# A change to a kernel

A Trainium2 kernel in Tile for eight cores. Each change is traced through the code before it is run; then its result is given, and at the end why.

## The inputs

From the reference program:

~~~python
kernel_name = 'mk_seq_preln_d1_jaxref_r2_2a0788'
~~~

The reference program's inputs, by name, type and shape, before any split over the cores:

~~~text
L0_attn_x: bfloat16 [4, 2048, 512]
L0_attn_Wq: bfloat16 [512, 1024]
L0_attn_Wk: bfloat16 [512, 1024]
L0_attn_Wv: bfloat16 [512, 1024]
L0_attn_Wo: bfloat16 [1024, 512]
L0_attn_Wa: bfloat16 [512, 16]
L0_attn_ba: bfloat16 [16]
L0_ffn_CB: bfloat16 [512, 512]
L0_ffn_SCB: bfloat16 [512]
L0_ffn_bias: bfloat16 [512]
~~~

## The kernel

This version passes the check below.

~~~python
from contextlib import ExitStack
import ml_dtypes
import numpy as np
from concourse import bass, mybir
from concourse.libnrt import PhysicalAddress, get_dma_mask_from_physical, logical_to_physical_core_id
BF = mybir.dt.bfloat16
F16 = mybir.dt.float16
F32 = mybir.dt.float32
AF = mybir.ActivationFunctionType
OP = mybir.AluOpType
ENG = mybir.EngineType
P = 128
D = 512
H = 16
NC = 8
BIG = 60000.0
GROUPS = [(c, c + 1) for c in range(NC)]
def input_shard_spec():
    return {"L0_attn_x": (("core_a", "core_b"), "hbm", None)}
def _peer(arm, r):
    lg = arm.logical - arm.logical % 8 + r
    ph = logical_to_physical_core_id(lg, arm.node_id_4, trn_type="TRN2")
    return ph, PhysicalAddress.from_phys(ph, node_id=arm.node_id_4)
def _popcount(m):
    return bin(m).count("1")
def _consts():
    t = np.arange(P)
    rh = np.zeros((96, H, P), np.float32)
    for b in range(H):
        rh[b, b, :] = -1
        rh[16 + b, b, :] = -1
    rh[32, :, :] = 1
    for m in range(1, 64):
        rh[32 + m, :, :] = ((t % 64) < m)[None, :]
    lh = np.zeros((64, 2, P), np.float32)
    lh[0, 0, 64:] = -BIG
    for m in range(1, 64):
        lh[m, 0, m] = -BIG
        lh[m, 1, 64 + m] = -BIG
    lh = np.repeat(lh[:, :, None, :], NC, axis=2)
    return rh.reshape(96, H * P).astype(np.float16), lh.reshape(64, 2 * NC * P).astype(np.float16)
def kernel(tc, ins, outs):
    nc = tc.nc
    x_d = ins["L0_attn_x"][0]
    out = outs[0].rearrange("b (h n) d -> (b h) n d", h=2)
    t_np = np.arange(P)
    every = nc.dram_tensor("gathered", [8, NC * P, D], BF)
    e_d = nc.dram_tensor("exp_l", [H, NC * P], BF)
    diag_d = nc.dram_tensor("diag_l", [NC, 2, H, H, P], F16)
    rh_n, lh_n = _consts()
    with ExitStack() as es:
        pool = lambda name, bufs=1, **k: es.enter_context(tc.sbuf_pool(name=name, bufs=bufs, **k))
        cst = pool("cst")
        keep = pool("keep")
        sm = pool("small", 4)
        work = pool("work", 2)
        ps = es.enter_context(tc.psum_pool(name="ps", bufs=1))
        mmt = lambda shape, dt=F32: ps.tile(shape, dt, name="mm", bufs=4)
        bigt = lambda: ps.tile([P, 2, 512], F32, name="big", bufs=2)
        nc.scalar.preload_act_table_set("natural_log_exp_and_others")
        xs = keep.tile([P, NC, D], BF, name="xs")
        xv = x_d.rearrange("(c p) d -> p c d", p=P)
        t8k = lambda shape: work.tile(shape, BF, name="t8k", bufs=6)
        t1k = lambda shape: work.tile(shape, BF, name="t1k", bufs=5)
        t4k = lambda shape, dt=BF: work.tile(shape, dt, name="t4k", bufs=9)
        wk = t8k([P, 4, 1024])
        wq = t8k([P, 4, 1024])
        wv = t8k([P, 4, 1024])
        cbf = t4k([P, 4, D])
        wview = {k: ins[k].rearrange("(o p) n -> p o n", p=P) for k in ("L0_attn_Wq", "L0_attn_Wk", "L0_attn_Wv", "L0_attn_Wo")}
        def wload(t, name, half):
            s = slice(half * 512, half * 512 + 512)
            nc.sync.dma_start(out=t[:, :, s], in_=wview[name][:, :, s])
        nc.sync.dma_start(out=xs[:, 0, :], in_=xv[:, 0, :])
        nc.sync.dma_start(out=xs[:, 1:3, :], in_=xv[:, 1:3, :])
        wload(wv, "L0_attn_Wv", 0)
        nc.sync.dma_start(out=xs[:, 3:5, :], in_=xv[:, 3:5, :])
        nc.sync.dma_start(out=xs[:, 5:8, :], in_=xv[:, 5:8, :])
        wload(wv, "L0_attn_Wv", 1)
        rh = [keep.tile([P, H, P], F16, name="rh%d" % k) for k in range(3)]
        for half in range(2):
            wload(wq, "L0_attn_Wq", half)
        for half in range(2):
            wload(wk, "L0_attn_Wk", half)
        scb = cst.tile([P, 4], BF, name="scb")
        nc.sync.dma_start(out=scb[:], in_=ins["L0_ffn_SCB"].rearrange("(o p) -> p o", p=P))
        nc.sync.dma_start(
            out=diag_d[:].rearrange("c k b e i -> (c k b) (e i)"),
            in_=nc.inline_tensor(np.zeros((1, H * P), np.float16), "c_zero")[0].partition_broadcast(2 * NC * H),
        )
        lh = keep.tile([P, 2, NC, P], F16, name="lh")
        nc.sync.dma_start(
            out=lh[64:128].rearrange("p a c j -> p (a c j)"), in_=nc.inline_tensor(lh_n, "c_lh")[:]
        )
        rh_c = nc.inline_tensor(rh_n, "c_rh")
        for k in range(3):
            nc.sync.dma_start(out=rh[k][32:128].rearrange("p h i -> p (h i)"), in_=rh_c[:])
        bias = cst.tile([P, D], BF, name="bias")
        nc.sync.dma_start(out=bias[:], in_=ins["L0_ffn_bias"][:].partition_broadcast(P))
        nc.sync.dma_start(out=cbf[:], in_=ins["L0_ffn_CB"].rearrange("(o p) k -> p o k", p=P))
        ident = cst.tile([P, P], BF, name="ident")
        nc.scalar.dma_start(out=ident[:], in_=nc.inline_tensor(np.eye(P, dtype=ml_dtypes.bfloat16), "c_ident")[:])
        wa = keep.tile([P, 4, H], BF, name="wa")
        nc.scalar.dma_start(out=wa[:], in_=ins["L0_attn_Wa"].rearrange("(o p) n -> p o n", p=P))
        ba2 = cst.tile([P, H], BF, name="ba2")
        nc.scalar.dma_start(out=ba2[:], in_=ins["L0_attn_ba"][:].partition_broadcast(P))
        tri = cst.tile([P, P], F16, name="tri")
        nc.scalar.dma_start(
            out=tri[:], in_=nc.inline_tensor((t_np[:, None] <= t_np[None, :]).astype(np.float16), "c_tri")[:]
        )
        ones = cst.tile([P, P], F16, name="ones")
        nc.gpsimd.memset(ones[:], 1.0)
        eps_ln = cst.tile([P, 1], F32, name="eps_ln")
        nc.gpsimd.memset(eps_ln[:], 1e-5)
        one_c = cst.tile([P, 1], F32, name="one_c")
        nc.gpsimd.memset(one_c[:], 1.0)
        gat = keep.tile([P, 7, D], BF, name="gat")
        sin = keep.tile([P, 8, 65], F32, name="sin")
        nc.gpsimd.memset(sin[:], 0.0)
        v1 = keep.tile([P, NC, H, 65], BF, name="v1")
        nc.gpsimd.memset(v1[:, :, :, 64:65], 1.0)
        sl = keep.tile([P, NC - 1, 8, 65], BF, name="sl")
        cc = es.enter_context(
            tc.collective(replica_groups=[list(range(8))], shared_outs=[sin[:], every[:], gat[:]], sems=1 + len(GROUPS))
        )
        xnt = keep.tile([P, 4, NC * P], BF, name="xnt")
        ktok, kpair = {}, [None]
        kt = keep.tile([P, 8, NC * P], BF, name="kt")
        cbt = keep.tile([P, 4, D], BF, name="cbt")
        w_all = keep.tile([P, NC, H], F32, name="w_all")
        dpair = keep.tile([P, NC, 8], F32, name="dpair")
        ppair = keep.tile([P, NC, 8], F32, name="ppair")
        fin = xs
        es.enter_context(tc.manual_schedule(engines={ENG.PE}))
        def layernorm(src, dst, tag):
            st = sm.tile([P, 6], F32, name="st_" + tag)
            nc.vector.bn_stats(st[:], src)
            mv = sm.tile([P, 2], F32, name="mv_" + tag)
            nc.vector.bn_aggr(mv[:], st[:])
            lv = sm.tile([P, 1], F32, name="lv_" + tag)
            nc.scalar.activation(lv[:], mv[:, 1:2], AF.Ln, bias=eps_ln[:])
            rs = sm.tile([P, 1], F32, name="rs_" + tag)
            nc.scalar.activation(rs[:], lv[:], AF.Exp, scale=-0.5)
            nc.vector.tensor_scalar(dst, src, mv[:, 0:1], rs[:], OP.subtract, OP.mult)
        last_dve = [None]
        def elu1(dst, src):
            e = t1k([P, D])
            nc.scalar.activation(e[:], src, AF.Exp)
            nc.vector.tensor_scalar(e[:], e[:], 1.0, None, OP.min)
            last_dve[0] = nc.vector.scalar_tensor_tensor(dst, src, 1.0, e[:], OP.add, OP.max)
        junk = mmt([P, D])
        for _ in range(40):
            nc.tensor.matmul(junk[:, 0:P], ones[:], ones[:], start=True, stop=True)
        gate = bigt()[:].rearrange("p a n -> p (a n)")
        xn_t = {}
        def stage_ln(c):
            xn_t[c] = t1k([P, D])
            layernorm(xs[:, c, :], xn_t[c][:], "a")
        def stage_t(c):
            tp = mmt([P, 4, P], BF)
            for o in range(4):
                nc.tensor.transpose(tp[:, o, :], xn_t[c][:, o * P : o * P + P], ident[:])
            nc.scalar.copy(xnt[:, :, c * P : c * P + P], tp[:])
        def stage_gate(c):
            for o in range(4):
                nc.tensor.matmul(
                    gate[:, c * H : c * H + H], xnt[:, o, c * P : c * P + P], wa[:, o, :], start=o == 0, stop=o == 3
                )
        def project(w, c, half):
            p = mmt([P, D])
            for o in range(4):
                nc.tensor.matmul(
                    p[:], xnt[:, o, c * P : c * P + P], w[:, o, half * 512 : half * 512 + 512], start=o == 0, stop=o == 3
                )
            return p
        def stage_k(c, half):
            p = project(wk, c, half)
            if half == 0:
                if c % 2 == 0:
                    kpair[0] = t4k([P, 2, 1024])
                ktok[c] = kpair[0][:, c % 2]
            elu1(ktok[c][:, half * 512 : half * 512 + 512], p[:])
        def stage_kt(c):
            tp = mmt([P, 8, P], BF)
            for p in range(8):
                nc.tensor.transpose(tp[:, p, :], ktok[c][:, p * P : p * P + P], ident[:])
            nc.scalar.copy(kt[:, :, c * P : c * P + P], tp[:])
        lh2 = keep.tile([P, 2, NC, H], F16, name="lh2")
        def stage_la():
            ba2f = cst.tile([P, H], F32, name="ba2f")
            nc.vector.tensor_scalar(ba2f[:], ba2[:], 2.0, None, OP.add)
            zb = work.tile([P, NC, H], F32, name="zb", bufs=1)
            nc.vector.tensor_tensor(
                zb[:], gate[:, 0:128].rearrange("p (c h) -> p c h", h=H),
                ba2f[:].unsqueeze(1).to_broadcast([P, NC, H]), OP.add,
            )
            za = work.tile([P, NC, H], F32, name="za", bufs=1)
            nc.scalar.activation(za[:], zb[:], AF.Abs)
            nc.scalar.activation(za[:], za[:], AF.Exp, scale=-1.0)
            nc.scalar.activation(za[:], za[:], AF.Ln, bias=one_c[:])
            la = work.tile([P, NC, H], F32, name="la", bufs=1)
            nc.vector.scalar_tensor_tensor(la[:], zb[:], 0.0, za[:], OP.min, OP.subtract)
            nc.vector.tensor_scalar(la[:], la[:], -87.0, None, OP.max)
            nc.vector.tensor_copy(lh2[:, 0], la[:])
            nc.vector.tensor_tensor(lh2[:, 1], la[:], lh2[:, 0], OP.subtract)
        def stage_lmm():
            lt = bigt()
            for c in range(NC):
                for part in range(2):
                    nc.tensor.matmul(
                        lt[0:16, c // 4, (c % 4) * P : (c % 4) * P + P], lh2[:, part, c, :], tri[:],
                        start=part == 0, stop=part == 1,
                    )
            ltv = lt[0:16].rearrange("p a n -> p (a n)")
            hl = t4k([H, 2, NC * P], F16)
            nc.vector.tensor_copy(hl[:, 0], ltv)
            nc.vector.tensor_tensor(hl[:, 1], ltv, hl[:, 0], OP.subtract)
            for part in range(2):
                nc.sync.dma_start(
                    out=bass.AP(
                        tensor=diag_d, offset=part * H * H * P,
                        ap=[[(H + 1) * P, H], [2 * H * H * P, NC], [1, P]],
                    ),
                    in_=hl[:, part].rearrange("p (c i) -> p c i", i=P),
                )
            for part in range(2):
                for a in range(2):
                    nc.sync.dma_start(
                        out=lh[32 + 16 * part : 48 + 16 * part, a],
                        in_=hl[:, part].rearrange("p (c i) -> p c i", i=P),
                    )
            for k, mat in ((1, tri), (2, ones)):
                for part in range(2):
                    nc.tensor.matmul(
                        gate[:, k * 128 : k * 128 + 128], mat[:], lh2[:, part], start=part == 0, stop=part == 1
                    )
            el = t4k([H, NC * P])
            nc.scalar.activation(el[:], ltv, AF.Exp)
            nc.sync.dma_start(out=e_d[:], in_=el[:])
            lsb = work.tile([P, NC, H], F32, name="zb", bufs=1)
            nc.vector.tensor_copy(lsb[:], gate[:, 128:256].rearrange("p (c h) -> p c h", h=H))
            tsb = work.tile([P, NC, H], F32, name="tsb", bufs=1)
            nc.vector.tensor_copy(tsb[:], gate[:, 256:384].rearrange("p (c h) -> p c h", h=H))
            nc.vector.tensor_tensor(w_all[:], tsb[:], lsb[:], OP.subtract)
            nc.scalar.activation(w_all[:], w_all[:], AF.Exp)
            cum = work.tile([P, NC, H], F32, name="cum", bufs=1)
            nc.gpsimd.memset(cum[:, 0, :], 0.0)
            for c in range(1, NC):
                nc.gpsimd.tensor_tensor(cum[:, c, :], cum[:, c - 1, :], tsb[:, c - 1, :], OP.add)
            for dst, src in ((dpair, tsb), (ppair, cum)):
                for par in range(2):
                    rows = slice(par * 64, par * 64 + 64)
                    nc.scalar.activation(
                        dst[rows], src[rows].rearrange("p c (i r) -> p c i r", r=2)[:, :, :, par], AF.Exp
                    )
        qt, qe, em = {}, {}, {}
        def stage_em(t2):
            em[t2] = t8k([P, 8, 512])
            ev = e_d[:].rearrange("(i r) n -> r i n", r=2)
            for par in range(2):
                nc.sync.dma_start(
                    out=em[t2][par * 64 : par * 64 + 64], in_=ev[par, :, t2 * 512 : t2 * 512 + 512].partition_broadcast(64)
                )
            qe[t2] = em[t2]
        def stage_q(t2, p):
            if p == 0:
                qt[t2] = t8k([P, 8, 512])
            pp = mmt([P, D])
            for o in range(4):
                nc.tensor.matmul(
                    pp[:], wq[:, o, p * P : p * P + P], xnt[:, o, t2 * 512 : t2 * 512 + 512], start=o == 0, stop=o == 3
                )
            elu1(qt[t2][:, p, :], pp[:])
        def stage_qe(t2, p):
            eng = nc.gpsimd if p % 2 else nc.vector
            eng.tensor_tensor(qe[t2][:, p, :], qt[t2][:, p, :], em[t2][:, p, :], OP.mult)
        dsb, at = {}, {}
        def stage_rh(c):
            nc.sync.dma_start(
                out=rh[c % 3][0:32].rearrange("p h i -> p (h i)"), in_=diag_d[c].rearrange("k b e i -> (k b) (e i)")
            )
        def stage_d(c, g):
            if g == 0:
                dsb[c] = t4k([P, 2, 2, 4, P])
            if True:
                for par in range(2):
                    dp = mmt([P, 4, P])
                    for a in range(2):
                        mv = rh[c % 3][:, g * 8 + par : g * 8 + 8 : 2, a * 64 : a * 64 + 64]
                        nc.tensor.matmul(dp[:, :, a * 64 : a * 64 + 64], lh[:, a, c, :], mv, start=True, stop=True)
                    nc.scalar.activation(dsb[c][:, g, par], dp[:], AF.Exp)
            if g == 1 and c + 3 < NC:
                stage_rh(c + 3)
        def stage_sc(c, g):
            t2, tl, tg = c // 4, slice((c % 4) * P, (c % 4) * P + P), slice(c * P, c * P + P)
            sc = bigt()
            scv = sc[:].rearrange("p r (i n) -> p r i n", n=P)
            for i in range(4):
                p = g * 4 + i
                for par in range(2):
                    rows = slice(par * 64, par * 64 + 64)
                    nc.tensor.matmul(scv[:, par, i, :], kt[rows, p, tg], qt[t2][rows, p, tl], start=True, stop=True)
            a = at[c, g] = dsb[c][:, g]
            nc.vector.tensor_tensor(a, scv, a, OP.mult)
        vw = {}
        def stage_v(c, half):
            p = project(wv, c, half)
            nc.scalar.copy(v1[:, c, half * 8 : half * 8 + 8, 0:64], p[:].rearrange("p (h d) -> p h d", d=64))
        def stage_vw(c):
            vw[c] = work.tile([P, H, 65], BF, name="vw", bufs=2)
            nc.gpsimd.tensor_tensor(
                vw[c][:], v1[:, c, :, :], w_all[:, c, :].unsqueeze(2).to_broadcast([P, H, 65]), OP.mult
            )
        s32 = [None]
        def stage_u(c):
            u = bigt()
            for p in range(8):
                for par in range(2):
                    h = 2 * p + par
                    nc.tensor.matmul(
                        u[par * 64 : par * 64 + 64, p // 4, (p % 4) * 65 : (p % 4) * 65 + 65],
                        ktok[c][:, h * 64 : h * 64 + 64], vw[c][:, h, :], start=True, stop=True,
                    )
            uv = u[:, :, 0:260].rearrange("p a (i d) -> p a i d", d=65)
            s_new = work.tile([P, 8, 65], F32, name="s32")
            sv = s_new[:].rearrange("p (a i) d -> p a i d", a=2)
            if c == 0:
                nc.vector.tensor_copy(sv, uv)
            else:
                tmp = work.tile([P, 8, 65], F32, name="s_tmp", bufs=1)
                nc.gpsimd.tensor_tensor(
                    tmp[:], s32[0][:], dpair[:, c, :].unsqueeze(2).to_broadcast([P, 8, 65]), OP.mult
                )
                nc.vector.tensor_tensor(sv, uv, tmp[:].rearrange("p (a i) d -> p a i d", a=2), OP.add)
            s32[0] = s_new
            if c + 1 < NC:
                nc.scalar.copy(sl[:, c, :, :], s_new[:])
        def exchange():
            s_out = s32[0]
            for arm in tc.SwitchCoreId([ENG.Pool], n=256):
                r = arm.logical % 8
                if r % 2 == 0:
                    ph, pa = _peer(arm, r + 1)
                    cc.remote_dma(
                        sin[:], s_out[:], remote_sem=cc.sems[0], pid=pa.pnc, routing_id=pa.rid,
                        dma_engine_mask=get_dma_mask_from_physical(arm.pa.phys, ph),
                    )
                else:
                    cc.wait_entry_barrier(synchronizes=[sin[:]])
                    ph, _ = _peer(arm, r - 1)
                    cc.wait_inc(cc.sems[0], _popcount(get_dma_mask_from_physical(ph, arm.pa.phys)), acquire=[sin[:]])
        def scale_cb():
            with tc.issue_after(last_dve[0].ins):
                scf = cst.tile([P, 4], F32, name="scf")
                nc.vector.tensor_scalar(scf[:], scb[:], 1.0 / 127.0, None, OP.mult)
                for o in range(4):
                    nc.vector.tensor_scalar(cbf[:, o, :], cbf[:, o, :], scf[:, o : o + 1], None, OP.mult)
        def stage_cb(o):
            tp = mmt([P, 4, P], BF)
            for k in range(4):
                nc.tensor.transpose(tp[:, k, :], cbf[:, o, k * P : k * P + P], ident[:])
            nc.scalar.copy(cbt[:, :, o * P : o * P + P], tp[:])
        sx, on, ot, x1t, x1b, yn, ynt = {}, {}, {}, {}, {}, {}, {}
        def stage_sx(c):
            sx[c] = work.tile([P, 8, 65], BF, name="sx")
            if c == 0:
                nc.gpsimd.tensor_copy(sx[c][:], sin[:])
                return
            st = work.tile([P, 8, 65], F32, name="s_tmp", bufs=1)
            nc.gpsimd.tensor_tensor(st[:], sin[:], ppair[:, c, :].unsqueeze(2).to_broadcast([P, 8, 65]), OP.mult)
            nc.gpsimd.tensor_tensor(sx[c][:], st[:], sl[:, c - 1, :, :], OP.add)
        def new_on(c):
            both = t4k([P, 2, 1024])
            on[c], ot[c] = both[:, 0], both[:, 1].rearrange("p (k n) -> p k n", n=P)
        def stage_av(c, groups):
            t2, tl = c // 4, slice((c % 4) * P, (c % 4) * P + P)
            if 0 in groups:
                new_on(c)
            ovs = {g: bigt() for g in groups}
            for g in groups:
                for i in range(4):
                    p = g * 4 + i
                    for par in range(2):
                        rows = slice(par * 64, par * 64 + 64)
                        nc.tensor.matmul(
                            ovs[g][:, par, i * 65 : i * 65 + 65], qe[t2][rows, p, tl], sx[c][rows, p, :],
                            start=i == 0, stop=False, skip_group_check=True,
                        )
            for g in groups:
                ov = ovs[g]
                for i in range(4):
                    for par in range(2):
                        h = g * 8 + 2 * i + par
                        nc.tensor.matmul(
                            ov[:, par, i * 65 : i * 65 + 65], at[c, g][:, par, i, :], v1[:, c, h, :],
                            start=False, stop=i == 3, skip_group_check=True,
                        )
                o4 = ov[:, :, 0:260].rearrange("p r (i d) -> p r i d", d=65)
                den = sm.tile([P, 2, 4], F32, name="den")
                nc.vector.tensor_scalar(den[:], o4[:, :, :, 64], 1e-6, None, OP.add)
                nc.vector.reciprocal(den[:], den[:])
                nc.vector.tensor_tensor(
                    on[c][:, g * 512 : g * 512 + 512].rearrange("p (i r d) -> p r i d", r=2, d=64),
                    o4[:, :, :, 0:64], den[:].unsqueeze(3).to_broadcast([P, 2, 4, 64]), OP.mult,
                )
        def stage_ot(c):
            tp = mmt([P, 8, P], BF)
            for p in range(8):
                nc.tensor.transpose(tp[:, p, :], on[c][:, p * P : p * P + P], ident[:])
            nc.scalar.copy(ot[c], tp[:])
        wo = [None]
        def load_wo():
            wo[0] = t8k([P, 8, D])
            nc.sync.dma_start(out=wo[0][:], in_=wview["L0_attn_Wo"])
        def stage_wo(c, mid):
            yp = mmt([P, D])
            for p in range(8):
                if p == 4:
                    mid()
                nc.tensor.matmul(yp[:], ot[c][:, p, :], wo[0][:, p, :], start=p == 0, stop=p == 7)
            x1 = work.tile([P, D], BF, name="x1")
            nc.vector.tensor_tensor(x1[:], yp[:], xs[:, c, :], OP.add)
            yn[c] = work.tile([P, D], BF, name="yn")
            layernorm(x1[:], yn[c][:], "b")
            x1b[c] = work.tile([P, D], F32, name="x1b")
            nc.gpsimd.tensor_tensor(x1b[c][:], x1[:], bias[:], OP.add)
        def stage_ynt(c):
            tp = mmt([P, 4, P], BF)
            for o in range(4):
                nc.tensor.transpose(tp[:, o, :], yn[c][:, o * P : o * P + P], ident[:])
            ynt[c] = work.tile([P, 4, P], BF, name="ynt")
            nc.scalar.copy(ynt[c][:], tp[:])
        def stage_ffn(c):
            fp = mmt([P, D])
            for o in range(4):
                nc.tensor.matmul(fp[:], ynt[c][:, o, :], cbt[:, o, :], start=o == 0, stop=o == 3)
            nc.vector.tensor_tensor(fin[:, c, :], fp[:], x1b[c][:], OP.add)
            for gi, (a, b) in enumerate(GROUPS):
                if b == c + 1:
                    store(gi, a, b)
        def store(gi, a, b):
            rows = slice(a * P, b * P)
            for arm in tc.SwitchCoreId([ENG.Pool, ENG.SP], n=256):
                r = arm.logical % 8
                last = b == NC
                if r:
                    ph, pa = _peer(arm, 0)
                    cc.remote_dma(
                        gat[:, r - 1, :] if last else every[r, rows, :],
                        fin[:, a, :],
                        remote_sem=cc.sems[1 + gi], pid=pa.pnc, routing_id=pa.rid,
                        dma_engine_mask=get_dma_mask_from_physical(arm.pa.phys, ph),
                    )
                else:
                    n = sum(_popcount(get_dma_mask_from_physical(_peer(arm, s)[0], arm.pa.phys)) for s in range(1, 8))
                    nc.sync.dma_start(out=out[0, rows, :], in_=fin[:, a, :])
                    if last:
                        cc.wait_inc(cc.sems[1 + gi], n, acquire=[gat[:]])
                        nc.sync.dma_start(out=out[1:8, rows, :].rearrange("r p d -> p r d"), in_=gat[:])
                    else:
                        cc.wait_inc(cc.sems[1 + gi], n, acquire=[every[:, rows, :]])
                        nc.sync.dma_start(out=out[1:8, rows, :], in_=every[1:8, rows, :])
        for c in range(3):
            stage_ln(c)
        stage_t(0)
        stage_t(1)
        for c in range(NC):
            if c + 3 < NC:
                stage_ln(c + 3)
            if c + 2 < NC:
                stage_t(c + 2)
            stage_gate(c)
            stage_v(c, 0)
        stage_la()
        nc.gpsimd.memset(lh[0:32], 1.0)
        for c in range(NC):
            stage_v(c, 1)
            if c == 4:
                stage_lmm()
                stage_em(0)
                for k in range(3):
                    stage_rh(k)
            stage_q(0, c)
        sc_list = [(c, g) for c in range(NC) for g in range(2)]
        d_list = list(sc_list)
        sc_next = lambda: stage_sc(*sc_list.pop(0)) if sc_list else None
        d_next = lambda: stage_d(*d_list.pop(0)) if d_list else None
        for c in range(NC):
            stage_k(c, 0)
            stage_k(c, 1)
            if c >= 1:
                d_next()
                stage_kt(c - 1)
            if c >= 2:
                stage_u(c - 2)
                sc_next()
            stage_vw(c)
            stage_qe(0, c)
            if c == 5:
                scale_cb()
        stage_em(1)
        d_next()
        stage_kt(NC - 1)
        stage_u(NC - 2)
        sc_next()
        for p in range(2):
            stage_q(1, p)
        stage_u(NC - 1)
        sc_next()
        exchange()
        d_next()
        for p in range(2, 8):
            stage_q(1, p)
            if p in (2, 3, 4, 5):
                stage_cb(p - 2)
            if p == 4:
                stage_sx(0)
                stage_sx(1)
        load_wo()
        for p in range(8):
            stage_qe(1, p)
        nop = lambda: None
        for k in range(NC + 2):
            more = len(sc_list) > 0
            if more:
                sc_next()
                d_next()
            if 1 <= k <= NC:
                stage_ot(k - 1)
            if k < NC:
                if k + 2 < NC:
                    stage_sx(k + 2)
                stage_av(k, [0] if more else [0, 1])
            if 3 <= k:
                stage_ffn(k - 3)
            if more:
                sc_next()
                d_next()
            second = (lambda: stage_av(k, [1])) if more else nop
            if 1 <= k <= NC:
                stage_wo(k - 1, second)
            else:
                second()
            if 2 <= k:
                stage_ynt(k - 2)
        stage_ffn(NC - 1)
~~~

## The check

Each version is built for the chip and then run in the instruction-level simulator with its race detector on. The run must end, and the outputs must be finite and agree with the reference within bounds. A version can fail by a data race, a semaphore race, a deadlock, NaN or inf, wrong values, a read of memory that it has not written, or a refusal by the build. The simulator fills memory that was never written with NaN and refuses most reads of bytes that still belong to an earlier tile. Tile gives a tile its slot at its first write; tiles of one tag take their slots in the order in which the code first writes them, while other ready work may be reordered; a deadlock over slots is found when the kernel is built.

## Change 1, to the kernel above

~~~diff
--- before.py
+++ after.py
@@ -23,22 +23,12 @@
     return ph, PhysicalAddress.from_phys(ph, node_id=arm.node_id_4)
 def _popcount(m):
     return bin(m).count("1")
-def _consts():
-    t = np.arange(P)
-    rh = np.zeros((96, H, P), np.float32)
+def _minus_one_hot():
+    rh = np.zeros((32, H, P), np.float32)
     for b in range(H):
         rh[b, b, :] = -1
         rh[16 + b, b, :] = -1
-    rh[32, :, :] = 1
-    for m in range(1, 64):
-        rh[32 + m, :, :] = ((t % 64) < m)[None, :]
-    lh = np.zeros((64, 2, P), np.float32)
-    lh[0, 0, 64:] = -BIG
-    for m in range(1, 64):
-        lh[m, 0, m] = -BIG
-        lh[m, 1, 64 + m] = -BIG
-    lh = np.repeat(lh[:, :, None, :], NC, axis=2)
-    return rh.reshape(96, H * P).astype(np.float16), lh.reshape(64, 2 * NC * P).astype(np.float16)
+    return rh.reshape(32, H * P).astype(np.float16)
 def kernel(tc, ins, outs):
     nc = tc.nc
     x_d = ins["L0_attn_x"][0]
@@ -47,7 +37,6 @@
     every = nc.dram_tensor("gathered", [8, NC * P, D], BF)
     e_d = nc.dram_tensor("exp_l", [H, NC * P], BF)
     diag_d = nc.dram_tensor("diag_l", [NC, 2, H, H, P], F16)
-    rh_n, lh_n = _consts()
     with ExitStack() as es:
         pool = lambda name, bufs=1, **k: es.enter_context(tc.sbuf_pool(name=name, bufs=bufs, **k))
         cst = pool("cst")
@@ -77,7 +66,7 @@
         nc.sync.dma_start(out=xs[:, 3:5, :], in_=xv[:, 3:5, :])
         nc.sync.dma_start(out=xs[:, 5:8, :], in_=xv[:, 5:8, :])
         wload(wv, "L0_attn_Wv", 1)
-        rh = [keep.tile([P, H, P], F16, name="rh%d" % k) for k in range(3)]
+        rh = [keep.tile([P, H, P], F16, name="rh%d" % k) for k in range(2)]
         for half in range(2):
             wload(wq, "L0_attn_Wq", half)
         for half in range(2):
@@ -88,13 +77,11 @@
             out=diag_d[:].rearrange("c k b e i -> (c k b) (e i)"),
             in_=nc.inline_tensor(np.zeros((1, H * P), np.float16), "c_zero")[0].partition_broadcast(2 * NC * H),
         )
-        lh = keep.tile([P, 2, NC, P], F16, name="lh")
-        nc.sync.dma_start(
-            out=lh[64:128].rearrange("p a c j -> p (a c j)"), in_=nc.inline_tensor(lh_n, "c_lh")[:]
-        )
-        rh_c = nc.inline_tensor(rh_n, "c_rh")
-        for k in range(3):
-            nc.sync.dma_start(out=rh[k][32:128].rearrange("p h i -> p (h i)"), in_=rh_c[:])
+        lh = keep.tile([P, NC // 2, P], F16, name="lh")
+        rh_c = nc.inline_tensor(_minus_one_hot(), "c_rh")
+        for k in range(2):
+            for q in (32, 96):
+                nc.sync.dma_start(out=rh[k][q : q + 32].rearrange("p h i -> p (h i)"), in_=rh_c[:])
         bias = cst.tile([P, D], BF, name="bias")
         nc.sync.dma_start(out=bias[:], in_=ins["L0_ffn_bias"][:].partition_broadcast(P))
         nc.sync.dma_start(out=cbf[:], in_=ins["L0_ffn_CB"].rearrange("(o p) k -> p o k", p=P))
@@ -114,7 +101,9 @@
         nc.gpsimd.memset(eps_ln[:], 1e-5)
         one_c = cst.tile([P, 1], F32, name="one_c")
         nc.gpsimd.memset(one_c[:], 1.0)
-        gat = keep.tile([P, 7, D], BF, name="gat")
+        gat = keep.tile([P, 2, 7, D], BF, name="gat")
+        for q in (0, 64):
+            nc.gpsimd.memset(lh[q : q + 32], 1.0)
         sin = keep.tile([P, 8, 65], F32, name="sin")
         nc.gpsimd.memset(sin[:], 0.0)
         v1 = keep.tile([P, NC, H, 65], BF, name="v1")
@@ -224,10 +213,10 @@
                     in_=hl[:, part].rearrange("p (c i) -> p c i", i=P),
                 )
             for part in range(2):
-                for a in range(2):
+                for odd in range(2):
+                    q = 64 * odd + 32 + 16 * part
                     nc.sync.dma_start(
-                        out=lh[32 + 16 * part : 48 + 16 * part, a],
-                        in_=hl[:, part].rearrange("p (c i) -> p c i", i=P),
+                        out=lh[q : q + 16], in_=hl[:, part].rearrange("p (k a i) -> p k a i", a=2, i=P)[:, :, odd]
                     )
             for k, mat in ((1, tri), (2, ones)):
                 for part in range(2):
@@ -275,22 +264,33 @@
             eng = nc.gpsimd if p % 2 else nc.vector
             eng.tensor_tensor(qe[t2][:, p, :], qt[t2][:, p, :], em[t2][:, p, :], OP.mult)
         dsb, at = {}, {}
-        def stage_rh(c):
-            nc.sync.dma_start(
-                out=rh[c % 3][0:32].rearrange("p h i -> p (h i)"), in_=diag_d[c].rearrange("k b e i -> (k b) (e i)")
-            )
-        def stage_d(c, g):
-            if g == 0:
-                dsb[c] = t4k([P, 2, 2, 4, P])
-            if True:
-                for par in range(2):
+        def stage_rh(k):
+            for odd in range(2):
+                nc.sync.dma_start(
+                    out=rh[k % 2][64 * odd : 64 * odd + 32].rearrange("p h i -> p (h i)"),
+                    in_=diag_d[2 * k + odd].rearrange("k b e i -> (k b) (e i)"),
+                )
+        def stage_d(k, g):
+            for par in range(2):
+                dps = []
+                for odd in range(2):
+                    if g == 0 and par == 0:
+                        dsb[2 * k + odd] = t4k([P, 2, 2, 4, P])
+                    rows = slice(64 * odd, 64 * odd + 64)
                     dp = mmt([P, 4, P])
-                    for a in range(2):
-                        mv = rh[c % 3][:, g * 8 + par : g * 8 + 8 : 2, a * 64 : a * 64 + 64]
-                        nc.tensor.matmul(dp[:, :, a * 64 : a * 64 + 64], lh[:, a, c, :], mv, start=True, stop=True)
-                    nc.scalar.activation(dsb[c][:, g, par], dp[:], AF.Exp)
-            if g == 1 and c + 3 < NC:
-                stage_rh(c + 3)
+                    nc.tensor.matmul(
+                        dp[:], lh[rows, k, :], rh[k % 2][rows, g * 8 + par : g * 8 + 8 : 2, :], start=True, stop=True
+                    )
+                    dps.append(dp)
+                for odd in range(2):
+                    nc.scalar.activation(dsb[2 * k + odd][:, g, par], dps[odd][:], AF.Exp)
+            for odd in range(2):
+                d = dsb[2 * k + odd][:, g].rearrange("p r i n -> p (r i) n")
+                nc.gpsimd.affine_select(
+                    out=d, in_=d, pattern=[[0, 8], [1, P]], compare_op=OP.is_ge, fill=0.0, base=0, channel_multiplier=-1
+                )
+            if g == 1 and k + 2 < NC // 2:
+                stage_rh(k + 2)
         def stage_sc(c, g):
             t2, tl, tg = c // 4, slice((c % 4) * P, (c % 4) * P + P), slice(c * P, c * P + P)
             sc = bigt()
@@ -442,11 +442,11 @@
             rows = slice(a * P, b * P)
             for arm in tc.SwitchCoreId([ENG.Pool, ENG.SP], n=256):
                 r = arm.logical % 8
-                last = b == NC
+                last = a - (NC - 2)
                 if r:
                     ph, pa = _peer(arm, 0)
                     cc.remote_dma(
-                        gat[:, r - 1, :] if last else every[r, rows, :],
+                        gat[:, last, r - 1, :] if last >= 0 else every[r, rows, :],
                         fin[:, a, :],
                         remote_sem=cc.sems[1 + gi], pid=pa.pnc, routing_id=pa.rid,
                         dma_engine_mask=get_dma_mask_from_physical(arm.pa.phys, ph),
@@ -454,9 +454,9 @@
                 else:
                     n = sum(_popcount(get_dma_mask_from_physical(_peer(arm, s)[0], arm.pa.phys)) for s in range(1, 8))
                     nc.sync.dma_start(out=out[0, rows, :], in_=fin[:, a, :])
-                    if last:
-                        cc.wait_inc(cc.sems[1 + gi], n, acquire=[gat[:]])
-                        nc.sync.dma_start(out=out[1:8, rows, :].rearrange("r p d -> p r d"), in_=gat[:])
+                    if last >= 0:
+                        cc.wait_inc(cc.sems[1 + gi], n, acquire=[gat[:, last]])
+                        nc.sync.dma_start(out=out[1:8, rows, :].rearrange("r p d -> p r d"), in_=gat[:, last])
                     else:
                         cc.wait_inc(cc.sems[1 + gi], n, acquire=[every[:, rows, :]])
                         nc.sync.dma_start(out=out[1:8, rows, :], in_=every[1:8, rows, :])
@@ -472,43 +472,41 @@
             stage_gate(c)
             stage_v(c, 0)
         stage_la()
-        nc.gpsimd.memset(lh[0:32], 1.0)
         for c in range(NC):
             stage_v(c, 1)
             if c == 4:
                 stage_lmm()
                 stage_em(0)
-                for k in range(3):
-                    stage_rh(k)
+                stage_rh(0)
+                stage_rh(1)
             stage_q(0, c)
         sc_list = [(c, g) for c in range(NC) for g in range(2)]
-        d_list = list(sc_list)
+        d_list = [(k, g) for k in range(NC // 2) for g in range(2)]
         sc_next = lambda: stage_sc(*sc_list.pop(0)) if sc_list else None
         d_next = lambda: stage_d(*d_list.pop(0)) if d_list else None
         for c in range(NC):
             stage_k(c, 0)
             stage_k(c, 1)
             if c >= 1:
-                d_next()
+                if c % 2:
+                    d_next()
                 stage_kt(c - 1)
             if c >= 2:
+                sc_next()
                 stage_u(c - 2)
-                sc_next()
             stage_vw(c)
             stage_qe(0, c)
             if c == 5:
                 scale_cb()
         stage_em(1)
-        d_next()
         stage_kt(NC - 1)
+        sc_next()
         stage_u(NC - 2)
-        sc_next()
         for p in range(2):
             stage_q(1, p)
+        sc_next()
         stage_u(NC - 1)
-        sc_next()
         exchange()
-        d_next()
         for p in range(2, 8):
             stage_q(1, p)
             if p in (2, 3, 4, 5):
@@ -516,6 +514,8 @@
             if p == 4:
                 stage_sx(0)
                 stage_sx(1)
+            if p in (5, 7):
+                d_next()
         load_wo()
         for p in range(8):
             stage_qe(1, p)
@@ -523,24 +523,28 @@
         for k in range(NC + 2):
             more = len(sc_list) > 0
             if more:
+                if k == 2:
+                    d_next()
                 sc_next()
-                d_next()
             if 1 <= k <= NC:
                 stage_ot(k - 1)
             if k < NC:
                 if k + 2 < NC:
                     stage_sx(k + 2)
                 stage_av(k, [0] if more else [0, 1])
+            if k == NC:
+                stage_ynt(k - 2)
             if 3 <= k:
                 stage_ffn(k - 3)
             if more:
                 sc_next()
+            if k == 1:
                 d_next()
             second = (lambda: stage_av(k, [1])) if more else nop
             if 1 <= k <= NC:
                 stage_wo(k - 1, second)
             else:
                 second()
-            if 2 <= k:
+            if 2 <= k != NC:
                 stage_ynt(k - 2)
         stage_ffn(NC - 1)
~~~

### Trace

1. The diff in order.
   - `_consts` becomes `_minus_one_hot`, a `[32, H*P]` f16 constant; the -BIG mask rows are gone.
   - `rh` goes from 3 tiles to 2. `lh` becomes `[P, NC//2, P]`.
   - Constant DMAs go to `rh[k][32:64]` and `[96:128]`. Memsets of 1.0 go to `lh[0:32]` and `lh[64:96]`.
   - `gat` becomes `[P, 2, 7, D]`.
   - `stage_lmm` scatters `hl` into `lh[64*odd + 32 + 16*part]`.
   - `stage_rh` and `stage_d` work on chunk pairs, with a new in-place Pool `affine_select`.
   - `store` uses `gat` for the last two chunks.
   - Schedule: `d_list` has 8 entries, `sc_next` comes before `stage_u`, the d calls move, and `stage_ynt(6)` moves ahead of `stage_ffn(5)`.

2. Space. Old: `lh` 2·8·128·2 = 4096, `rh` 3·4096 = 12288, `gat` 7·512·2 = 7168; sum 23552 bytes per partition. New: `lh` 1024, `rh` 8192, `gat` 14336; sum 23552. No growth. PSUM tags are untouched: 4 mm banks plus two 2-bank bigs make 8.

3. Are all 128 rows of `lh` and `rh` written before they are read? For `lh`, rows 0-31 and 64-95 come from the memsets. With odd=0, q = 32 and 48; with odd=1, q = 96 and 112; 16 rows each. For `rh`, rows 32-63 and 96-127 come from the constant. Rows 0-31 and 64-95 come from `stage_rh`, where `(k b)` of `diag_d[2k+odd]` is 2·16 = 32 rows. Every byte has a writer, and `stage_rh(0)`, `stage_rh(1)` and `stage_lmm` all precede the first `d_next()`.

4. Are the shapes and the chunk map right? `hl[:, part]` is `[16, 1024]`, split as k=4, a=2, i=128; `[:, :, odd]` gives `[16,4,128]`, equal to `lh[q:q+16]`, and index k holds chunk 2k+odd. The matmul for (k, odd) contracts 64 rows. The first 32 are ones times the diagonal, giving L_i in hi plus lo. The last 32 are L_j hi and lo times -1 on the head's own row. The sum is L_i - L_j with j on the output partition. Heads `g*8+par : g*8+8 : 2` are four, so the output is 4·128 = 512 fp32, exactly one bank.

5. The two matmuls use row tiles 0 and 64 and may overlap. The Trainium skill's PSUM page warns that different row tiles must not write one bank at the same time. Each has its own `dp = mmt([P, 4, P])`, and two live tiles do not share a bank. A reused mm slot waits for its exp reader, so the previous writer is finished. No collision.

6. Does the mask come out the right way round? The affine value is 0·(r i) + 1·n - partition, kept where it is at least 0, so query n ≥ key j is kept. `stage_sc` has keys as the stationary columns, so the partition is the key. That is causal with the diagonal included, as -BIG was before (`lh[m,0,m]` paired with i < m). The view `p (r i) n` is `[P,8,128]`, matching the pattern. The operand is bf16 SBUF on Pool; no PSUM operand is involved.

7. The upper triangle is no longer masked before `AF.Exp`. Can it overflow? For i < j, L_i - L_j is the sum of -la over up to 127 tokens. `ba2f` adds 2.0, so a gate logit near 2 with spread 1 costs about 0.18 per token, near 23 in all; exp(23) is about 1e10, finite in bf16. Overflow needs more than 88, an average of about 0.7 per token. `la` is floored at -87, so the code does not exclude it, and the input scale is not printed. Even an inf would be replaced by `fill=0.0` rather than multiplied, but an inf on the way could be flagged. This stays a small residual risk.

8. Does every `stage_sc` have its `dsb`? d runs (0,0), (0,1), (1,0), (1,1) at c = 1, 3, 5, 7; (2,0), (2,1) at p = 5, 7; (3,0) at k = 1; (3,1) at k = 2 before its sc. sc runs (0,0)..(2,1) at c = 2..7: c=2 needs d(0,0), c=3 needs d(0,1), c=6 needs d(1,0), c=7 needs d(1,1), and each is issued earlier or in the same trip ahead of it. (3,0) and (3,1) follow the loop. k=0 takes (4,*), k=1 (5,*), k=2 (6,*), k=3 (7,*). All have sources. At k=4 `more` is false and both lists are empty.

9. t4k has 9 slots. First writes in order: cbf, hl, el, kp0, d0, d1, kp1, kp2, d2; that is nine. d3 needs one back: hl and el are freed by DMAs and vector work that do not wait on later PE work. kp3 takes the other. d4 and d5 at p=5 take kp0 and kp1, whose last reads are `stage_u(1)` and `stage_u(3)`, well before. on0 can take cbf (all four `stage_cb` done by p=5) or kp2. Tightest point, k=1 after `new_on(1)`: d1..d5, on0, on1 are seven, plus d6 and d7 make nine. d0 was freed by `stage_av(0,[1])` in trip k=0, ahead on PE. on2 at k=2 then has d1 (freed by `stage_av(1,[1])`) and on0 (freed by `stage_wo(0)`). No cycle.

10. PSUM order. `stage_d` holds two mm tiles at once and both are drained by ACT, so four slots suffice. Swapping sc and u only rotates the big slots; sc waits on affine_select, whose input is an ACT exp of an earlier PE matmul, while u waits on `vw`. Neither depends on a later PE instruction. `mid()` in `stage_wo` uses only bigs.

11. `rh[k % 2]` is refilled by `stage_rh(k + 2)` after `stage_d(k,1)`: refills are for k=2 and 3 only, and Tile orders the DMA behind the reading matmuls.

12. Tail: `2 <= k != NC` skips only k=8, where `stage_ynt(6)` now runs before `stage_ffn(5)`. yn(6) was written at k=7. ynt has two slots: ynt(4) was consumed by `stage_ffn(4)` at k=7, so 5 and 6 fit. k=9 runs ffn(6), then ynt(7), and ffn(7) follows. Nothing is skipped or doubled.

13. `store`: `last` is 0 for a=6, 1 for a=7 and negative otherwise. Senders write disjoint `gat[:, last, r-1, :]`, each chunk on its own `cc.sems[1 + gi]`, and core 0 acquires `gat[:, last]` with an unchanged count before its DMA. The DMA shape is `[P,7,D]` on both sides. `gat` remains in `shared_outs` whole, and nobody writes it locally. Chunks 0..5 keep `every`.

14. `exchange` waits on Pool of odd cores; the affine_selects of k=2,3 may queue behind it. Even cores send a state that needs no data from the odd ones, so the wait ends and no cross-core cycle forms.

15. Weighing: the riskiest new access is the Pool in-place select, between the ACT exp and the DVE multiply; Tile orders both sides through the same `dsb` tile, and the pattern's sign is right. The t4k peak of exactly nine closes through `stage_av(0,[1])`. The unmasked exp is the only open point, and plausible gates keep it finite. A pass is forecast.

Verdict before the run: it passes the check (chance of passing: 84 in 100).

### Result

The version passed the check.

## Why change 1 passed

A near version read memory that it had not written, or went out of bounds:

~~~text
concourse.bass_interp.WorkerFailure: Worker process crashed during simulation: 3 (exit code 1), 4 (exit code 1), 5 (exit code 1), 6 (exit code 1), 7 (exit code 1), 8 (exit code 1)
Worker 3 raised RuntimeError: Attempt to read data for sbuf tensor t4k_1844 (id: 166) accessed memory that's potentially conflicting with
- t4k_114 (line 54, id: 10)
(The other workers' errors are in this exception's `raised`, and on stderr.)
~~~

From that version to this one:

~~~diff
--- before.py
+++ after.py
@@ -524,4 +524,6 @@
             more = len(sc_list) > 0
             if more:
+                if k == 2:
+                    d_next()
                 sc_next()
             if 1 <= k <= NC:
@@ -537,5 +539,5 @@
             if more:
                 sc_next()
-            if k in (1, 2):
+            if k == 1:
                 d_next()
             second = (lambda: stage_av(k, [1])) if more else nop
~~~

What the near version got wrong is when `stage_d` fills the second half of a chunk pair. `stage_d(3, 0)` first writes `dsb[6]` and `dsb[7]`, but only their `[:, 0]` halves. `stage_sc(6, 1)` reads `dsb[6][:, 1]`, which only `stage_d(3, 1)` writes.

Eight `sc_next` calls precede the final loop, so `k == 2` takes (6,0) and (6,1). Of the eight `d_list` entries, four go at c = 1, 3, 5, 7, two at p = 5 and 7, and (3,0) at `k == 1`. The line `if k == 2:` with its `d_next()`, ahead of that trip's first `sc_next()`, issues (3,1) before both reads.

The near version called it under `if k in (1, 2):`, after the trip's second `sc_next()`. There `stage_sc(6, 1)` came before any writer of its half. The tile already held a slot through its g=0 half, so the unwritten half still carried an older tile's bytes. The message says this: a read through `t4k_1844` met memory of `t4k_114`, likely `dsb[6]` over `cbf`, since the message gives no code names.

The rule, from the check's text and the message, is that most reads of bytes still belonging to an earlier tile are refused. Tile orders a read only after writers already issued in the code.

On a chip. No chip run of this version is shown, and a pass in the simulator leaves that open.

The trace in hindsight. The forecast was right. Step 8 decided it: it lists all 8 d calls against the 16 sc calls and puts "(3,1) at k=2 before its sc", exactly what the near version lacked. Step 9's count of nine t4k slots also recounts.

Step 14 is false in "`exchange` waits on Pool of odd cores" if the wait for the arrival is meant: the `cc.wait_inc` there only declares a count and holds no engine. The later reads of `sin` in `stage_sx` wait for it, and Pool stalls there. That no cross-core cycle forms stands for this run, since it ended; the state that an even core sends, `s32[0]`, is computed from that core's own tokens and needs no data from the odd ones.

Step 7 rested on a guess about the gate logits. The result settles that, for these inputs, the unmasked exp caused no failure; other inputs are not run.

To carry over. When one call now fills halves of two chunks' tiles and the calls are spread by hand through a schedule, list every producer call beside every consumer call and check each half, because a tile whose first half is written already owns a slot with old bytes in the other half.
